# A change to a kernel

A Trainium2 kernel in raw Bass. Each change is traced through the code before it is run; then its result is given, and at the end why.

## The inputs

The reference program's inputs, by name, type and shape:

~~~text
x: float32 [32, 64, 1024]
itok_B_0_15: int32 [32]
L0_cond_weights: float32 [16, 64, 64]
L0_ffn_w: float32 [1024, 1024]
L0_ffn_b: float32 [1024]
L1_cond_weights: float32 [16, 64, 64]
L1_ffn_q_weight: int32 [1024, 1024]
L1_ffn_q_scale: float32 [16384]
L1_ffn_bias: float32 [1024]
L1_ffn_lora_A: float32 [8, 1024]
L1_ffn_lora_B: float32 [1024, 8]
~~~

## The kernel

This version passes the check below.

~~~python
from contextlib import ExitStack
import numpy as np
import concourse.bass as bass
from concourse import mybir
F32 = mybir.dt.float32
F32R = mybir.dt.float32r
I32 = mybir.dt.int32
I8 = mybir.dt.int8
ALU = mybir.AluOpType
ACT = mybir.ActivationFunctionType
P = 128
BANK = 512
THRESHOLD = 0.05
LORA_SCALING = 32.0 / 8.0
NF4_LEVELS = [-1.0, -0.6961928009986877, -0.5250730514526367, -0.39491748809814453,
              -0.28444138169288635, -0.18477343022823334, -0.09105003625154495, 0.0,
              0.07958029955625534, 0.16093020141124725, 0.24611230194568634, 0.33791524171829224,
              0.44070982933044434, 0.5626170039176941, 0.7229568362236023, 1.0]
NF4_ZERO = 7
def line_through(a, level_a, b, level_b):
    f = np.float32
    want = (f(level_a), f(level_b))
    def near(v):
        up = down = f(v)
        yield up
        for _ in range(200):
            up, down = np.nextafter(up, f(9)), np.nextafter(down, f(-9))
            yield up
            yield down
    for slope in near((float(level_b) - float(level_a)) / (b - a)):
        for offset in near(float(level_a) - a * float(slope)):
            if all(f(q * float(slope) + float(offset)) == w for q, w in zip((a, b), want)):
                return float(slope), float(offset)
    raise ValueError("no such line")
def nf4_lines():
    lv = [np.float32(x) for x in NF4_LEVELS]
    z = NF4_ZERO
    above = [line_through(k, lv[z + k], k + 1, lv[z + k + 1]) for k in (1, 3, 5, 7)]
    below = [line_through(-k, -lv[z - k], -k - 1, -lv[z - k - 1]) for k in (1, 3, 5)]
    below.append((-0.5, 1.0 - 0.5 * z))
    for q in range(16):
        d = q - z
        up = max(0.0, *(np.float32(d * s + o) for s, o in above))
        down = max(0.0, *(np.float32(d * s + o) for s, o in below))
        assert np.float32(up) - np.float32(down) == lv[q]
    return above, below
def build(nc, x, itok, mix0, w0, b0, mix1, q_weight, q_scale, b1, lora_a, lora_b, out):
    B, C, T = x.shape
    NCOND = mix0.shape[0]
    G = q_scale.shape[0] * 64 // T // T * (T // 64)
    R = lora_a.shape[0]
    NT = B * C // P
    KB = T // P
    NH = T // BANK
    HB = KB // NH
    ND = KB * NH
    GH = G // NH
    NL = 4
    NC = NL - 1
    LR = 2
    assert C * 2 == P and NH == 2 and ND == NT and G == 16 and R == 8
    above, below = nf4_lines()
    x_v = x.rearrange("(t s) c f -> t (s c) f", s=2)
    out_v = out.rearrange("(t s) c f -> t (s c) f", s=2)
    w0_v = w0.rearrange("(k p) o -> k p o", p=P)
    q_v = q_weight.rearrange("(o p) (h i) -> o h p i", p=P, h=NH)
    scale_v = q_scale.rearrange("(o p g) -> p o g", p=P, g=G)
    lora_b_v = lora_b.rearrange("(o p) r -> p o r", p=P)
    with ExitStack() as ctx:
        def sb(name, shape, dt):
            return ctx.enter_context(nc.sbuf_tensor(name, shape, dt))
        def ps(name, shape):
            return ctx.enter_context(nc.psum_tensor(name, shape, F32))
        def sem(name):
            return ctx.enter_context(nc.semaphore(name))
        X = sb("X", [P, NT, T], F32)
        xin = sb("xin", [P, 2, T], F32)
        T0 = sb("T0", [P, KB, T], F32R)
        Wh = sb("Wh", [P, KB, T], F32R)
        Wl = sb("Wl", [P, KB, T], F32R)
        hh = sb("hh", [P, 2, KB, P], F32R)
        hl = sb("hl", [P, 2, KB, P], F32R)
        ys = sb("ys", [P, BANK], F32)
        yh = sb("yh", [P, NH, BANK], F32R)
        yl = sb("yl", [P, NH, BANK], F32R)
        col_scale = sb("col_scale", [P, T], F32)
        bias = sb("bias", [P, T], F32)
        mix_raw = sb("mix_raw", [P, P], F32)
        mix_h = sb("mix_h", [P, 2, P], F32R)
        mix_l = sb("mix_l", [P, 2, P], F32R)
        loraA = sb("loraA", [P, T], F32R)
        loraB = sb("loraB", [P, T], F32R)
        scales = sb("scales", [P, KB, G], F32)
        ident = sb("ident", [P, P], F32)
        q_raw = sb("q_raw", [P, BANK], I32)
        q_mid = sb("q_mid", [P, 2, BANK], I8)
        side_p = sb("side_p", [P, 2, BANK], F32)
        side_n = sb("side_n", [P, BANK], F32)
        tok = sb("tok", [1, B], I32)
        def w_raw(k):
            return X[:, NT - KB + k, :]
        ones = X[:, 7, 0:P]
        a_raw = X[:, 6, :]
        b_wide = X[:, 5, :].rearrange("p (o r) -> p o r", o=KB)
        b_raw = X[:, 4, 0:KB * R].rearrange("p (o r) -> p o r", o=KB)
        xT = [ps(f"xT{h}", [P, HB, P]) for h in range(NH)]
        acc = [ps(f"acc{n}", [P, BANK]) for n in range(NH)]
        z = ps("z", [P, BANK])
        wT = ps("wT", [P, HB, P])
        line = [ps(f"line{j}", [P, BANK]) for j in range(LR)]
        wT_flat = wT[:, :, :].rearrange("p b c -> p (b c)")
        xT_flat = xT[1][:, :, :].rearrange("p b c -> p (b c)")
        z_last = [z[:, :], xT[0][:, :, :].rearrange("p b c -> p (b c)"), xT_flat]
        NP = 2
        PART = BANK // NP
        acc_part = [acc[1][:, 0:PART], line[0][:, 0:PART]]
        z_part = [z[:, 0:PART], wT_flat[:, 0:PART]]
        col_sum = [wT_flat, xT_flat]
        s_tok = sem("s_tok")
        s_xin = [sem(f"s_xin{k}") for k in range(2)]
        s_win = [sem(f"s_win{k}") for k in range(KB)]
        s_mixin = sem("s_mixin")
        s_b0 = sem("s_b0")
        s_b1 = sem("s_b1")
        s_scales = sem("s_scales")
        s_ain = sem("s_ain")
        s_bin = sem("s_bin")
        s_qin = sem("s_qin")
        s_out = sem("s_out")
        s_zero = sem("s_zero")
        s_ident = sem("s_ident")
        s_fill = sem("s_fill")
        s_settled = sem("s_settled")
        s_xb = sem("s_xb")
        s_xT = sem("s_xT")
        s_hh = sem("s_hh")
        s_hl = sem("s_hl")
        s_acc = sem("s_acc")
        s_ys = sem("s_ys")
        s_yh = sem("s_yh")
        s_ylt0 = sem("s_ylt0")
        s_yl0 = sem("s_yl0")
        s_yl1 = sem("s_yl1")
        s_mixh = sem("s_mixh")
        s_mixl = sem("s_mixl")
        s_z = sem("s_z")
        s_zs = sem("s_zs")
        s_res = sem("s_res")
        s_neg = sem("s_neg")
        s_T0 = sem("s_T0")
        s_sign = sem("s_sign")
        s_abs = sem("s_abs")
        s_abs2 = sem("s_abs2")
        s_sum = sem("s_sum")
        s_colsum = sem("s_colsum")
        s_colscale = sem("s_colscale")
        s_ah = sem("s_ah")
        s_al = sem("s_al")
        s_b4 = sem("s_b4")
        s_bT = sem("s_bT")
        s_loraB = sem("s_loraB")
        s_qmid = sem("s_qmid")
        s_line = sem("s_line")
        s_max = sem("s_max")
        s_lev = sem("s_lev")
        s_wn = sem("s_wn")
        s_wT = sem("s_wT")
        s_Wh = sem("s_Wh")
        s_Wl = sem("s_Wl")
        LAST = 2 * NT - 1
        abs_order = [k ^ 1 for k in range(KB)]
        def need(eng, s, v):
            if not isinstance(v, int) or v > 0:
                eng.wait_ge(s, v)
        def tile_of(g, layer):
            return X[:, bass.ds(g - layer * NT, 1), :].rearrange("p a f -> p (a f)")
        def half_of(g, layer, n):
            return tile_of(g, layer)[:, n * BANK:(n + 1) * BANK]
        def exists(g):
            return not isinstance(g, int) or 0 <= g <= LAST
        def layer_of(g, layer):
            return g // NT if isinstance(g, int) else layer
        def has_piece(d, layer):
            return 0 <= d < ND if isinstance(d, int) else layer == 0
        def steps(eng, one, loop, start=None, last=None):
            for layer in range(2):
                first = layer * NT
                if start and layer == 0:
                    start()
                else:
                    one(first, 0, layer)
                    one(first + 1, 1, layer)
                with eng.Fori(first // 2 + 1, (first + NT) // 2 - 1) as i:
                    loop["i"] = i
                    for parity in range(2):
                        one(2 * i + parity, parity, layer)
                one(first + NT - 2, 0, layer)
                if last and layer == 1:
                    last()
                else:
                    one(first + NT - 1, 1, layer)
        def half_index(g, off, parity, loop):
            if isinstance(g, int):
                return (g + off) // 2
            return loop["i"] + (parity + off) // 2
        block = ctx.enter_context(nc.Block())
        @block.sync
        def _(sp):
            loop = {}
            def load_x(g, parity, layer):
                need(sp, s_xT, NH * (g - 1))
                need(sp, s_xb, g - 1)
                if layer == 0:
                    src = x_v[bass.ds(g, 1)].rearrange("a p f -> p (a f)")
                else:
                    sp.wait_ge(s_res, NH * (g - NT + 1))
                    src = tile_of(g, layer)
                sp.dma_start(xin[:, parity, :], src).then_inc(s_xin[parity], 16)
            def load_mix(g, layer):
                need(sp, s_mixl, g)
                table = mix1 if layer else mix0
                for s in range(2):
                    c = sp.value_load(tok[0:1, bass.ds(2 * (g - layer * NT) + s, 1)],
                                      min_val=0, max_val=NCOND - 1)
                    sp.dma_start(mix_raw[s * C:(s + 1) * C, s * C:(s + 1) * C],
                                 table[bass.ds(c, 1)].rearrange("a c d -> c (a d)")
                                 ).then_inc(s_mixin, 16)
            def load_q(d, o, parity):
                need(sp, s_qmid, d)
                sp.dma_start(q_raw[:, :], q_v[bass.ds(o, 1), parity].rearrange("a p i -> p (a i)")
                             ).then_inc(s_qin, 16)
            def store(g):
                sp.wait_ge(s_res, NH * (g + 1))
                sp.dma_start(out_v[bass.ds(g - NT, 1)].rearrange("a p f -> p (a f)"),
                             tile_of(g, 1)).then_inc(s_out, 16)
            load_x(0, 0, 0)
            for k in range(KB):
                sp.dma_start(w_raw(k), w0_v[k]).then_inc(s_win[k], 16)
                if k == 1:
                    sp.dma_start(tok[:, :], itok.rearrange("(a b) -> a b", a=1)).then_inc(s_tok, 16)
            load_x(1, 1, 0)
            load_q(0, 0, 0)
            sp.wait_ge(s_tok, 16)
            sp.wait_ge(s_fill, 4)
            load_mix(0, 0)
            for r in range(4):
                sp.dma_start(a_raw[32 * r:32 * r + R, :], lora_a).then_inc(s_ain, 16)
            sp.dma_start(scales[:, :, :], scale_v).then_inc(s_scales, 16)
            def one(g, parity, layer):
                if exists(g + 2):
                    load_x(g + 2, parity, layer_of(g + 2, layer))
                if layer == 0 and isinstance(g, int) and g == NT - 2:
                    sp.wait_ge(s_xb, NT)
                    sp.dma_start(bias[:, :], b1.rearrange("(a f) -> a f", a=1).to_broadcast([P, T])
                                 ).then_inc(s_b1, 16)
                if exists(g + 1):
                    load_mix(g + 1, layer_of(g + 1, layer))
                if layer == 0 and not (isinstance(g, int) and g + 1 >= ND):
                    load_q(g + 1, half_index(g, 1, parity, loop), 1 - parity)
                if layer == 1 and not (isinstance(g, int) and g - 2 < NT):
                    store(g - 2)
            steps(sp, one, loop)
            store(LAST - 1)
            done = 0
            for j, width in enumerate([BANK] + [PART] * NP):
                sp.wait_ge(s_res, NH * LAST + 1 + j)
                sp.dma_start(out_v[NT - 1][:, done:done + width],
                             tile_of(LAST, 1)[:, done:done + width]).then_inc(s_out, 16)
                done += width
            sp.wait_ge(s_out, 16 * (NT + NP))
        @block.gpsimd
        def _(pool):
            loop = {}
            def settle():
                pool.sem_inc(s_settled, 1)
            def add_bias(g, parity, layer):
                pool.wait_ge(s_xin[parity], 16 * ((g // 2 if isinstance(g, int) else loop["gi"])
                                                  + 1))
                if isinstance(g, int) and g == 0:
                    pool.wait_ge(s_b0, 16)
                if isinstance(g, int) and g == NT:
                    pool.wait_ge(s_b1, 16)
                settle()
                pool.tensor_tensor(tile_of(g, layer), xin[:, parity, :], bias[:, :], ALU.add
                                   ).then_inc(s_xb, 1)
            def low_y(g, n):
                pool.wait_ge(s_yh, NH * g + n + 1)
                settle()
                pool.tensor_tensor(yl[:, n, :], ys[:, :], yh[:, n, :].bitcast(F32), ALU.subtract
                                   ).then_inc(s_yl0, 1)
            def weight(d, parity, o):
                lev = side_p[:, parity, :]
                pool.wait_ge(s_max, 2 * NC * (d + 1))
                settle()
                pool.tensor_tensor(lev, lev, side_n[:, :], ALU.subtract).then_inc(s_lev, 1)
                pool.wait_ge(s_lev, d + 1)
                settle()
                sc = scales[:, bass.ds(o, 1), parity * GH:(parity + 1) * GH].rearrange(
                    "p a g -> p (a g)").unsqueeze(2).to_broadcast([P, GH, BANK // GH])
                lev3 = lev.rearrange("p (g i) -> p g i", g=GH)
                pool.tensor_tensor(lev3, lev3, sc, ALU.mult).then_inc(s_wn, 1)
            pool.memset(ident[:, :], 0.0).then_inc(s_zero, 1)
            pool.wait_ge(s_zero, 1)
            pool.affine_select(out=ident[:, :], in_=ident[:, :], compare_op=ALU.not_equal, fill=1.0,
                               base=0, pattern=[[-1, P]], channel_multiplier=1).then_inc(s_ident, 1)
            add_bias(0, 0, 0)
            for j in range(1, KB - 1):
                pool.wait_ge(s_abs, j + 1)
                if j == KB - 2:
                    pool.wait_ge(s_abs2, 1)
                if j == 1:
                    pool.tensor_tensor(col_scale[:, :], w_raw(abs_order[0]), w_raw(abs_order[1]),
                                       ALU.add).then_inc(s_sum, 1)
                else:
                    pool.wait_ge(s_sum, j - 1)
                    pool.tensor_tensor(col_scale[:, :], col_scale[:, :], w_raw(abs_order[j]),
                                       ALU.add).then_inc(s_sum, 1)
            pool.wait_ge(s_scales, 16)
            def one(g, parity, layer):
                if exists(g + 1):
                    loop["gi"] = half_index(g, 1, parity, loop)
                    add_bias(g + 1, 1 - parity, layer_of(g + 1, layer))
                if isinstance(g, int) and g == 0:
                    pool.wait_ge(s_xb, 2)
                    pool.wait_ge(s_ah, 1)
                    pool.tensor_tensor(loraA[64:P, :], a_raw[64:P, :], loraA[64:P, :].bitcast(F32),
                                       ALU.subtract).then_inc(s_al, 1)
                    pool.wait_ge(s_al, 1)
                if layer == 0:
                    if not (isinstance(g, int) and g == 0):
                        low_y(g, 0)
                    weight(g, parity, half_index(g, 0, parity, loop))
                    if not (isinstance(g, int) and g == 0):
                        low_y(g, 1)
            steps(pool, one, loop)
        @block.scalar
        def _(act):
            loop = {}
            def high_x(g, parity):
                for h in range(NH):
                    act.wait_ge(s_xT, NH * g + h + 1)
                    if h == 0:
                        need(act, s_acc, NH * (g - 1))
                    act.activation(hh[:, parity, h * HB:(h + 1) * HB, :], xT[h][:, :, :], ACT.Copy
                                   ).then_inc(s_hh, 1)
            def high_mix(g, parity):
                act.wait_ge(s_mixin, 32 * (g + 1))
                need(act, s_z, NH * (g - 1))
                act.activation(mix_h[:, parity, :], mix_raw[:, :], ACT.Copy).then_inc(s_mixh, 1)
            def high_y(g, n, layer):
                m = NH * g + n
                need(act, s_z, m - 1)
                if layer == 0 and not (isinstance(g, int) and g == 0):
                    act.wait_ge(s_ys, m - NH + 1)
                    src = ys[:, :]
                else:
                    act.wait_ge(s_acc, m + 1)
                    src = acc[n][:, :]
                act.activation(yh[:, n, :], src, ACT.Copy).then_inc(s_yh, 1)
            def lines(d, parity, start, stop):
                if start == 0:
                    act.wait_ge(s_qin, 16 * (d + 1))
                    need(act, s_line, 2 * NL * (d - 1))
                    act.activation(q_mid[:, parity, :], q_raw[:, :], ACT.Copy,
                                   bias=-float(NF4_ZERO)).then_inc(s_qmid, 1)
                    act.wait_ge(s_qmid, d + 1)
                for number in range(start, stop):
                    side, j = divmod(number, NL)
                    slope, offset = (above, below)[side][j]
                    if j == 0 and side == 0:
                        need(act, s_wT, d - 1)
                        dst = side_p[:, parity, :]
                    elif j == 0:
                        need(act, s_lev, d)
                        dst = side_n[:, :]
                    else:
                        c = NC * side + j - 1
                        need(act, s_max, 2 * NC * d + c - LR + 1)
                        if isinstance(d, int) and d == 0:
                            act.wait_ge(s_loraB, NH)
                        dst = line[c % LR][:, :]
                    act.activation(dst, q_mid[:, parity, :], ACT.Copy, scale=slope, bias=offset
                                   ).then_inc(s_line, 1)
            def high_w(d, parity, o):
                act.wait_ge(s_wT, d + 1)
                act.activation(Wh[:, parity * HB:(parity + 1) * HB, bass.ds(o * P, P)], wT[:, :, :],
                               ACT.Copy).then_inc(s_Wh, 1)
            act.dma_start(b_raw, lora_b_v).then_inc(s_bin, 16)
            act.dma_start(bias[:, :], b0.rearrange("(a f) -> a f", a=1).to_broadcast([P, T])
                          ).then_inc(s_b0, 16)
            high_x(0, 0)
            for k in abs_order:
                if k % 2:
                    act.wait_ge(s_win[k], 16)
                    act.activation(T0[:, k, :], w_raw(k), ACT.Sign).then_inc(s_sign, 1)
                    act.wait_ge(s_sign, k // 2 + 1)
                else:
                    act.wait_ge(s_T0, k + 1)
                act.activation(w_raw(k), w_raw(k), ACT.Abs).then_inc(s_abs, 1)
                if k == KB - 1:
                    high_x(1, 1)
            def start():
                for n in range(NH):
                    high_y(0, n, 0)
                high_x(2, 0)
                high_mix(0, 0)
                for h in range(NH):
                    act.wait_ge(s_bT, h + 1)
                    act.activation(loraB[:, h * BANK:(h + 1) * BANK], line[h][:, :], ACT.Copy
                                   ).then_inc(s_loraB, 1)
                lines(0, 0, 0, 3)
                act.wait_ge(s_ain, 64)
                act.activation(loraA[:, :], a_raw, ACT.Copy).then_inc(s_ah, 1)
                lines(0, 0, 3, 6)
                for n in range(NH):
                    act.wait_ge(s_colsum, n + 1)
                    act.activation(col_scale[:, n * BANK:(n + 1) * BANK], col_sum[n], ACT.Copy,
                                   scale=1.0 / T).then_inc(s_colscale, 1)
                lines(0, 0, 6, 8)
                high_mix(1, 1)
                lines(1, 1, 0, 1)
                high_y(1, 0, 0)
                lines(1, 1, 1, 6)
                high_w(0, 0, 0)
                lines(1, 1, 6, 8)
                high_y(1, 1, 0)
            def one(g, parity, layer):
                if exists(g + 1):
                    high_x(g + 1, 1 - parity)
                high_mix(g, parity)
                if layer == 0:
                    lines(g, parity, 0, 4)
                high_y(g, 0, layer)
                if layer == 0:
                    lines(g, parity, 4, 6)
                if has_piece(g - 1, layer):
                    high_w(g - 1, 1 - parity, half_index(g, -1, parity, loop))
                if layer == 0:
                    lines(g, parity, 6, 8)
                high_y(g, 1, layer)
            def last():
                high_mix(LAST, LAST % 2)
                high_y(LAST, 0, 1)
                for q in range(NP):
                    act.wait_ge(s_acc, NH * LAST + 2 + q)
                    act.wait_ge(s_z, NH * LAST)
                    act.activation(yh[:, 1, q * PART:(q + 1) * PART], acc_part[q], ACT.Copy
                                   ).then_inc(s_yh, 1)
            steps(act, one, loop, start, last)
        @block.vector
        def _(dve):
            loop = {}
            def low_mix(g, parity):
                dve.wait_ge(s_mixh, g + 1)
                dve.tensor_tensor(mix_l[:, parity, :], mix_raw[:, :],
                                  mix_h[:, parity, :].bitcast(F32), ALU.subtract
                                  ).then_inc(s_mixl, 1)
            def low_x(g, parity):
                for h in range(NH):
                    dve.wait_ge(s_hh, NH * g + h + 1)
                    blocks = slice(h * HB, (h + 1) * HB)
                    dve.tensor_tensor(hl[:, parity, blocks, :], xT[h][:, :, :],
                                      hh[:, parity, blocks, :].bitcast(F32), ALU.subtract
                                      ).then_inc(s_hl, 1)
            def leave_y(g, n, layer):
                m = NH * g + n
                if isinstance(g, int) and g == 0:
                    dve.wait_ge(s_yh, n + 1)
                    dve.tensor_tensor(yl[:, n, :], acc[n][:, :], yh[:, n, :].bitcast(F32),
                                      ALU.subtract).then_inc(s_ylt0, 1)
                elif layer == 0:
                    dve.wait_ge(s_acc, m + 1)
                    need(dve, s_yl0, m - NH)
                    if isinstance(g, int) and g == 1:
                        dve.wait_ge(s_colscale, n + 1)
                    dve.tensor_tensor(ys[:, :], acc[n][:, :],
                                      col_scale[:, n * BANK:(n + 1) * BANK], ALU.mult
                                      ).then_inc(s_ys, 1)
                else:
                    dve.wait_ge(s_yh, m + 1)
                    dve.tensor_tensor(yl[:, n, :], acc[n][:, :], yh[:, n, :].bitcast(F32),
                                      ALU.subtract).then_inc(s_yl1, 1)
            def result(g, n, layer, bank=z[:, :]):
                dve.wait_ge(s_z, NH * g + n + 1)
                dve.wait_ge(s_xb, g + 1)
                t = half_of(g, layer, n)
                dve.tensor_tensor(t, t, bank, ALU.add).then_inc(s_res, 1)
            def scale_z(n):
                dve.wait_ge(s_z, n + 1)
                dve.wait_ge(s_colscale, n + 1)
                dve.tensor_tensor(z[:, :], z[:, :], col_scale[:, n * BANK:(n + 1) * BANK],
                                  ALU.mult).then_inc(s_zs, 1)
                dve.wait_ge(s_zs, n + 1)
            def maxima(d, parity, start, stop):
                for c in range(start, stop):
                    side, j = divmod(c, NC)
                    dst = side_n[:, :] if side else side_p[:, parity, :]
                    dve.wait_ge(s_line, 2 * NL * d + NL * side + j + 2)
                    if j == 0:
                        ins = dve.scalar_tensor_tensor(dst, dst, 0.0, line[c % LR][:, :],
                                                       ALU.max, ALU.max)
                    else:
                        dve.wait_ge(s_max, 2 * NC * d + c)
                        ins = dve.tensor_tensor(dst, dst, line[c % LR][:, :], ALU.max)
                    ins.then_inc(s_max, 1)
            def low_w(d, parity, o):
                dve.wait_ge(s_Wh, d + 1)
                part = (slice(None), slice(parity * HB, (parity + 1) * HB), bass.ds(o * P, P))
                dve.tensor_tensor(Wl[part], wT[:, :, :], Wh[part].bitcast(F32), ALU.subtract
                                  ).then_inc(s_Wl, 1)
            for where, value in ((X[:, 5, :], 0.0), (mix_raw[:, :], 0.0), (ones, 1.0),
                                 (a_raw, 0.0)):
                dve.memset(where, value).then_inc(s_fill, 1)
            dve.wait_ge(s_bin, 16)
            dve.wait_ge(s_fill, 1)
            dve.tensor_scalar(b_raw, b_raw, LORA_SCALING, None, ALU.mult).then_inc(s_b4, 1)
            dve.wait_ge(s_b4, 1)
            for c in (0, 64):
                dve.tensor_copy(b_wide[:, :, c:c + R].bitcast(F32R), b_raw).then_inc(s_b4, 1)
            dve.wait_ge(s_b4, 3)
            for c in (32, 96):
                dve.tensor_tensor(b_wide[:, :, c:c + R], b_raw, b_wide[:, :, 0:R],
                                  ALU.subtract).then_inc(s_b4, 1)
            for k in range(KB):
                if k % 2:
                    dve.wait_ge(s_abs, k)
                    dve.scalar_tensor_tensor(T0[:, k, :], w_raw(k), THRESHOLD,
                                             T0[:, k, :].bitcast(F32), ALU.is_ge, ALU.mult
                                             ).then_inc(s_T0, 1)
                else:
                    dve.wait_ge(s_win[k], 16)
                    dve.tensor_scalar(T0[:, k, :], w_raw(k), -THRESHOLD, None, ALU.is_le
                                      ).then_inc(s_neg, 1)
                    dve.wait_ge(s_neg, k // 2 + 1)
                    dve.scalar_tensor_tensor(T0[:, k, :], w_raw(k), THRESHOLD,
                                             T0[:, k, :].bitcast(F32), ALU.is_ge, ALU.subtract
                                             ).then_inc(s_T0, 1)
                if k == 0:
                    low_x(0, 0)
            low_x(1, 1)
            def start():
                for n in range(NH):
                    leave_y(0, n, 0)
                dve.wait_ge(s_abs, KB)
                dve.tensor_tensor(w_raw(abs_order[-2]), w_raw(abs_order[-2]),
                                  w_raw(abs_order[-1]), ALU.add).then_inc(s_abs2, 1)
                low_x(2, 0)
                low_mix(0, 0)
                maxima(0, 0, 0, 4)
                leave_y(1, 0, 0)
                maxima(0, 0, 4, 6)
                scale_z(0)
                result(0, 0, 0)
                low_mix(1, 1)
                maxima(1, 1, 0, 4)
                low_w(0, 0, 0)
                maxima(1, 1, 4, 6)
                leave_y(1, 1, 0)
                scale_z(1)
            def one(g, parity, layer):
                if exists(g - 2):
                    result(g - 2, 1, layer_of(g - 2, layer))
                if exists(g + 1):
                    low_x(g + 1, 1 - parity)
                low_mix(g, parity)
                if layer == 0:
                    maxima(g, parity, 0, 1)
                leave_y(g, 0, layer)
                if layer == 0:
                    maxima(g, parity, 1, 2)
                if exists(g - 1):
                    result(g - 1, 0, layer_of(g - 1, layer))
                if layer == 0:
                    maxima(g, parity, 2, 4)
                if has_piece(g - 1, layer):
                    low_w(g - 1, 1 - parity, half_index(g, -1, parity, loop))
                if layer == 0:
                    maxima(g, parity, 4, 6)
                leave_y(g, 1, layer)
            def low_part(q):
                dve.wait_ge(s_yh, NH * LAST + 2 + q)
                cols = slice(q * PART, (q + 1) * PART)
                dve.tensor_tensor(yl[:, 1, cols], acc_part[q], yh[:, 1, cols].bitcast(F32),
                                  ALU.subtract).then_inc(s_yl1, 1)
            def result_part(q):
                dve.wait_ge(s_z, NH * LAST + 2 + q)
                t = half_of(LAST, 1, 1)[:, q * PART:(q + 1) * PART]
                dve.tensor_tensor(t, t, z_part[q], ALU.add).then_inc(s_res, 1)
            def last():
                result(LAST - 2, 1, 1)
                low_mix(LAST, LAST % 2)
                leave_y(LAST, 0, 1)
                result(LAST - 1, 0, 1, z_last[0])
                result(LAST - 1, 1, 1, z_last[1])
                low_part(0)
                result(LAST, 0, 1, z_last[2])
                low_part(1)
                result_part(0)
                result_part(1)
            steps(dve, one, loop, start, last)
        @block.tensor
        def _(pe):
            loop = {}
            def turn_x(g, parity):
                pe.wait_ge(s_xin[parity], 16 * ((g // 2 if isinstance(g, int) else loop["gi"]) + 1))
                need(pe, s_hl, NH * g)
                for k in range(KB):
                    mm = pe.transpose(xT[k // HB][:, k % HB, :], xin[:, parity, k * P:(k + 1) * P],
                                      ident[:, :])
                    if k % HB == HB - 1:
                        mm.then_inc(s_xT, 1)
            def main(g, n, parity, layer, bank=None, cols=None):
                bank = acc[n][:, :] if bank is None else bank
                cols = slice(n * BANK, (n + 1) * BANK) if cols is None else cols
                before = layer_of(g - 1, layer)
                if isinstance(g, int) and g == 1:
                    pe.wait_ge(s_ylt0, n + 1)
                elif before == 0:
                    pe.wait_ge(s_ys, NH * (g - 2) + n + 1)
                else:
                    pe.wait_ge(s_yl1, NH * (g - 1 - NT) + n + 1)
                if n == 0:
                    pe.wait_ge(s_hl, NH * (g + 1))
                if layer == 0:
                    terms = [(hh, T0), (hl, T0)]
                else:
                    terms = [(hh, Wh), (hl, Wh), (hh, Wl)]
                for k in range(KB):
                    if isinstance(g, int) and g == NT and k % HB == 0:
                        pe.wait_ge(s_Wl, ND // NH * (n + 1) - 1 + k // HB)
                    for j, (a, b) in enumerate(terms):
                        mm = pe.matmul(bank, a[:, parity, k, :], b[:, k, cols],
                                       start=(k == 0 and j == 0),
                                       stop=(k == KB - 1 and j == len(terms) - 1))
                mm.then_inc(s_acc, 1)
            def main_first():
                pe.wait_ge(s_hl, NH)
                for k in range(KB):
                    if k == KB - 2:
                        turn_x(1, 1)
                    pe.wait_ge(s_T0, k + 1)
                    for n in range(NH):
                        for a in (hh, hl):
                            mm = pe.matmul(acc[n][:, :], a[:, 0, k, :],
                                           T0[:, k, n * BANK:(n + 1) * BANK],
                                           start=(k == 0 and a is hh),
                                           stop=(k == KB - 1 and a is hl))
                        if k == KB - 1:
                            mm.then_inc(s_acc, 1)
            def mix(g, n, parity, layer, bank=None):
                m = NH * g + n
                if bank is None:
                    need(pe, s_res, m)
                    bank = z[:, :]
                if isinstance(g, int) and g == 0:
                    pe.wait_ge(s_ylt0, n + 1)
                elif layer == 0:
                    pe.wait_ge(s_yl0, m - NH + 1)
                else:
                    pe.wait_ge(s_yl1, m - NH * NT + 1)
                if n == 0:
                    pe.wait_ge(s_mixl, g + 1)
                mix_terms(bank, parity, n, slice(0, BANK))
            def mix_terms(bank, parity, n, cols):
                terms = [(mix_h, yh), (mix_h, yl), (mix_l, yh)]
                for j, (a, b) in enumerate(terms):
                    mm = pe.matmul(bank, a[:, parity, :], b[:, n, cols], start=(j == 0),
                                   stop=(j == len(terms) - 1))
                mm.then_inc(s_z, 1)
            def turn_w(d, parity, o):
                pe.wait_ge(s_wn, d + 1)
                need(pe, s_Wl, d)
                for j in range(HB):
                    k = parity * HB + j
                    pe.matmul(wT[:, j, :], side_p[:, parity, j * P:(j + 1) * P], ident[:, :],
                              is_transpose=True, start=True, stop=False)
                    mm = pe.matmul(wT[:, j, :], loraA[:, k * P:(k + 1) * P],
                                   loraB[:, bass.ds(o * P, P)], start=False, stop=True)
                mm.then_inc(s_wT, 1)
            pe.wait_ge(s_ident, 1)
            turn_x(0, 0)
            pe.wait_ge(s_b4, 5)
            for o in range(KB):
                mm = pe.transpose(line[o // HB][:, o % HB * P:(o % HB + 1) * P], b_wide[:, o, :],
                                  ident[:, :])
                if o % HB == HB - 1:
                    mm.then_inc(s_bT, 1)
            def start():
                main_first()
                turn_x(2, 0)
                main(1, 0, 1, 0)
                pe.wait_ge(s_sum, KB - 2)
                pe.wait_ge(s_fill, 3)
                pe.wait_ge(s_hl, NH * 3)
                for n in range(NH):
                    pe.matmul(col_sum[n], ones, col_scale[:, n * BANK:(n + 1) * BANK],
                              start=True, stop=True).then_inc(s_colsum, 1)
                mix(0, 0, 0, 0)
                main(1, 1, 1, 0)
                mix(0, 1, 0, 0)
                pe.wait_ge(s_colscale, NH)
                pe.wait_ge(s_loraB, NH)
                pe.wait_ge(s_al, 1)
                turn_w(0, 0, 0)
            def one(g, parity, layer):
                if exists(g + 1):
                    loop["gi"] = half_index(g, 1, parity, loop)
                    turn_x(g + 1, 1 - parity)
                main(g, 0, parity, layer)
                if exists(g - 1):
                    mix(g - 1, 0, 1 - parity, layer_of(g - 1, layer))
                if has_piece(g - 1, layer):
                    turn_w(g - 1, 1 - parity, half_index(g, -1, parity, loop))
                main(g, 1, parity, layer)
                if exists(g - 1):
                    mix(g - 1, 1, 1 - parity, layer_of(g - 1, layer))
            def last():
                parity = LAST % 2
                main(LAST, 0, parity, 1)
                mix(LAST - 1, 0, 1 - parity, 1)
                mix(LAST - 1, 1, 1 - parity, 1, z_last[1])
                for q in range(NP):
                    main(LAST, 1, parity, 1, acc_part[q],
                         slice(BANK + q * PART, BANK + (q + 1) * PART))
                    if q == 0:
                        mix(LAST, 0, parity, 1, z_last[2])
                pe.wait_ge(s_res, NH * (LAST - 1) + 1)
                for q in range(NP):
                    pe.wait_ge(s_yl1, NH * (LAST - NT) + 2 + q)
                    mix_terms(z_part[q], parity, 1, slice(q * PART, (q + 1) * PART))
            steps(pe, one, loop, start, last)
def kernel(**inputs):
    import numpy as _np
    import concourse.bacc as _bacc
    from concourse import mybir as _mybir
    from concourse.bass_utils import run_bass_kernel_spmd as _run
    names = ["x", "itok_B_0_15", "L0_cond_weights", "L0_ffn_w", "L0_ffn_b", "L1_cond_weights",
             "L1_ffn_q_weight", "L1_ffn_q_scale", "L1_ffn_bias", "L1_ffn_lora_A", "L1_ffn_lora_B"]
    nc = _bacc.Bacc("TRN2", target_bir_lowering=False, num_devices=1, dynamic_dma_scratch_size=1024)
    arrays, args = {}, []
    for name in names:
        a = _np.ascontiguousarray(inputs[name])
        arrays[f"in_{name}"] = a
        args.append(nc.dram_tensor(f"in_{name}", a.shape, _mybir.dt.from_np(a.dtype),
                                   kind="ExternalInput").ap())
    shape = arrays["in_x"].shape
    args.append(nc.dram_tensor("out_0", shape, _mybir.dt.float32, kind="ExternalOutput").ap())
    build(nc, *args)
    r = _run(nc, [arrays], core_ids=[0])
    return r.results[0]["out_0"]
~~~

## The check

Each version is built for the chip and then run in the instruction-level simulator with its race detector on. The run must end, and the outputs must be finite and agree with the reference within bounds. A version can fail by a data race, a semaphore race, a deadlock, NaN or inf, wrong values, a read of memory that it has not written, or a refusal by the build. The simulator fills memory that was never written with NaN and refuses most reads of bytes that still belong to an earlier tile.

## Change 1, to the kernel above

~~~diff
--- before.py
+++ after.py
@@ -326,12 +326,12 @@
                     pool.tensor_tensor(loraA[64:P, :], a_raw[64:P, :], loraA[64:P, :].bitcast(F32),
                                        ALU.subtract).then_inc(s_al, 1)
                     pool.wait_ge(s_al, 1)
-                if layer == 0:
-                    if not (isinstance(g, int) and g == 0):
-                        low_y(g, 0)
+                if layer == 0 and not (isinstance(g, int) and g == 0):
+                    low_y(g, 0)
+                if layer == 0:
                     weight(g, parity, half_index(g, 0, parity, loop))
-                    if not (isinstance(g, int) and g == 0):
-                        low_y(g, 1)
+                if layer == 0 and not (isinstance(g, int) and g == 0):
+                    low_y(g, 1)
             steps(pool, one, loop)
         @block.scalar
         def _(act):
@@ -433,11 +433,11 @@
                 high_y(g, 0, layer)
                 if layer == 0:
                     lines(g, parity, 4, 6)
+                if layer == 0:
+                    lines(g, parity, 6, 8)
+                high_y(g, 1, layer)
                 if has_piece(g - 1, layer):
                     high_w(g - 1, 1 - parity, half_index(g, -1, parity, loop))
-                if layer == 0:
-                    lines(g, parity, 6, 8)
-                high_y(g, 1, layer)
             def last():
                 high_mix(LAST, LAST % 2)
                 high_y(LAST, 0, 1)
@@ -572,11 +572,11 @@
                     result(g - 1, 0, layer_of(g - 1, layer))
                 if layer == 0:
                     maxima(g, parity, 2, 4)
+                if layer == 0:
+                    maxima(g, parity, 4, 6)
+                leave_y(g, 1, layer)
                 if has_piece(g - 1, layer):
                     low_w(g - 1, 1 - parity, half_index(g, -1, parity, loop))
-                if layer == 0:
-                    maxima(g, parity, 4, 6)
-                leave_y(g, 1, layer)
             def low_part(q):
                 dve.wait_ge(s_yh, NH * LAST + 2 + q)
                 cols = slice(q * PART, (q + 1) * PART)
@@ -709,11 +709,13 @@
                 main(g, 0, parity, layer)
                 if exists(g - 1):
                     mix(g - 1, 0, 1 - parity, layer_of(g - 1, layer))
-                if has_piece(g - 1, layer):
+                if has_piece(g - 1, layer) and isinstance(g, int) and g == NT:
                     turn_w(g - 1, 1 - parity, half_index(g, -1, parity, loop))
                 main(g, 1, parity, layer)
                 if exists(g - 1):
                     mix(g - 1, 1, 1 - parity, layer_of(g - 1, layer))
+                if has_piece(g - 1, layer) and not (isinstance(g, int) and g == NT):
+                    turn_w(g - 1, 1 - parity, half_index(g, -1, parity, loop))
             def last():
                 parity = LAST % 2
                 main(LAST, 0, parity, 1)
~~~

### Trace

1. The diff by hunk:
   - Pool `one`: the `layer == 0` block is split into three conditions around `low_y` and `weight`. It touches `yl`, `side_p`, s_yl0, s_lev, s_wn.
   - ACT `one`: `high_w(g-1)` moves behind `lines(g, 6, 8)` and `high_y(g, 1)`. It touches `wT`, `Wh`, s_wT, s_Wh.
   - DVE `one`: `low_w(g-1)` moves behind `maxima(g, 4, 6)` and `leave_y(g, 1)`. It touches `wT`, `Wh`, `Wl`, s_Wl.
   - PE `one`: `turn_w(g-1)` moves behind `main(g, 1)` and `mix(g-1, 1)`, except at g == NT, where it keeps its place. It touches `wT`, s_wn, s_Wl, s_wT.

2. Pool hunk. For g = 0 the result is `weight` alone; for other layer 0 pieces it is `low_y(g,0)`, `weight`, `low_y(g,1)`; layer 1 gives nothing. The emitted sequence is the same as before. Closed.

3. Constants. `BANK` is 512, NH == 2, so T = 1024, KB = 8, HB = 4, and ND = 16 = NT. `start` covers g = 0 and 1; the loop `Fori(1, 7)` covers g = 2 to 13; then g = 14, 15, 16 are emitted as integers. Piece 0 is handled in `start`, unchanged on ACT, DVE and PE.

4. First trip, g = 2. PE issues `turn_x(3)`, `main(2,0)`, `mix(1,0)`, `main(2,1)`, `mix(1,1)`, `turn_w(1)`. Can `mix(1,1)` wait on something behind `turn_w(1)`? It needs s_res 3 and s_yl0 2. DVE gives s_res 3 by `result(1,0)` in its own g = 2 trip, before `leave_y(2,1)`; Pool gives s_yl0 2 by `low_y(1,1)` at g = 1. Neither needs piece 1's transpose. ACT's `high_y(2,1)` needs s_ys 4, and DVE's `leave_y(2,1)` needs s_acc 6 from `main(2,1)`, already ahead of `turn_w(1)`. ACT then meets `act.wait_ge(s_wT, d + 1)` with 2, and DVE meets s_Wh 2. No cycle here.

5. Middle trips. At g = 3, ACT's `need(act, s_wT, d - 1)` asks for 2, which `turn_w(1)` supplies at the end of PE's g = 2 trip. `turn_w(2)` needs s_Wl 2, supplied by `low_w(1)` at the end of DVE's g = 2 trip. The write of `wT` is therefore behind the last reader of the preceding piece, and `Wl` subtraction is behind s_Wh. `side_p` is rewritten only after s_wT for the piece of equal parity. Both memory suspicions close on `need(pe, s_Wl, d)` and the s_wT wait. At g = 15 the same order handles piece 14, leaving s_Wl at 15.

6. Trip g = 16, the layer boundary. `has_piece(15, 1)` is true for the integer 15. PE takes the first branch: after `main(16,0)` and `mix(15,0)` it issues `turn_w(15)`, then `main(16,1)`. `main(16,0)` waits for s_Wl 8 // 1 - 1 + k//HB, that is 7 and then 8, both already met. `turn_w(15)` needs s_wn 16 and s_Wl 15, also reachable. s_wT reaches 16.

7. `main(16,1)` is the question: who delivers its s_Wl values? `pe.wait_ge(s_Wl, ND // NH * (n + 1) - 1 + k // HB)` gives 8*2 - 1 = 15 at k = 0 and 16 at k = 4. The last increment, 16, can come only from `low_w(15)`. Its `mm.then_inc(s_acc, 1)` comes after k = 7, so s_acc cannot pass 33 until s_Wl is 16.

8. On DVE at g = 16, `low_w(15)` now follows `leave_y(16, 1, 1)`. That takes the layer 1 branch, `dve.wait_ge(s_yh, m + 1)` with m = 33, so s_yh 34.

9. On ACT, s_yh 34 is the increment of `high_y(16, 1, 1)`. Layer 1 takes `act.wait_ge(s_acc, m + 1)`, s_acc 34, which is the increment of `main(16,1)`. ACT's own `high_w(15)`, needed by `low_w(15)` for s_Wh 16, is behind that same wait.

10. Could any other increment break the ring? s_Wl is incremented only in `low_w`, once for each piece, and s_acc only by the `main` variants. PE is stopped at the k = 4 wait with `main(16,1)` unfinished. ACT is stopped at s_acc 34 and DVE at s_yh 34. Keeping `turn_w(15)` early on PE delivers s_wT 16 but neither consumer reaches it. The ring follows.

11. Remaining places. Later layer 1 trips have no piece, so nothing else moved. The operands are unchanged, and there is no growth in space or new engine access. No earlier unordered access appeared in steps 4 and 5.

12. Forecast: layer 0 proceeds, then at g = 16 PE waits for s_Wl 16, DVE for s_yh 34 and ACT for s_acc 34, each held by the next. This depends on program order and counts alone, so it occurs on every schedule and the run hangs.

Verdict before the run: it deadlocks (chance of passing: 2 in 100).

### Result

The version deadlocked.

~~~text
DeadlockException: Deadlock detected!
simulate(): machine quiescent with 31 timeline(s) still parked — deadlock:
  core 0 I-1214: parked on SemWait { wait: SyncWait { sync_type: semaphore, id: 135, ant_name: Some("s_z"), wait_mode: sem_ge_imm, wait_value: Some(32), wait_reg: None }, receive_overhead_ns: 4 }
  core 0 I-1748: parked on SemWait { wait: SyncWait { sync_type: semaphore, id: 129, ant_name: Some("s_yh"), wait_mode: sem_ge_imm, wait_value: Some(34), wait_reg: None }, receive_overhead_ns: 7 }
  core 0 I-2456: parked on SemWait { wait: SyncWait { sync_type: semaphore, id: 158, ant_name: Some("s_Wl"), wait_mode: sem_ge_imm, wait_value: Some(16), wait_reg: None }, receive_overhead_ns: 29 }
[cut]
~~~

## Trying a fix

Steps 7 to 9 found the ring: s_Wl 16 is PE's wait in `main(16,1)`, s_yh 34 DVE's in `leave_y(16,1)`. ACT stops earlier than step 9 says: s_z 32 precedes s_acc 34 in `high_y(16,1)`, and `mix(15,1)` follows `main(16,1)`. The remaining parked lines are cut.

~~~diff
--- before.py
+++ after.py
@@ -436,6 +436,8 @@
                 if layer == 0:
                     lines(g, parity, 6, 8)
+                if has_piece(g - 1, layer) and isinstance(g, int) and g == NT:
+                    high_w(g - 1, 1 - parity, half_index(g, -1, parity, loop))
                 high_y(g, 1, layer)
-                if has_piece(g - 1, layer):
+                if has_piece(g - 1, layer) and not (isinstance(g, int) and g == NT):
                     high_w(g - 1, 1 - parity, half_index(g, -1, parity, loop))
             def last():
@@ -575,6 +577,8 @@
                 if layer == 0:
                     maxima(g, parity, 4, 6)
+                if has_piece(g - 1, layer) and isinstance(g, int) and g == NT:
+                    low_w(g - 1, 1 - parity, half_index(g, -1, parity, loop))
                 leave_y(g, 1, layer)
-                if has_piece(g - 1, layer):
+                if has_piece(g - 1, layer) and not (isinstance(g, int) and g == NT):
                     low_w(g - 1, 1 - parity, half_index(g, -1, parity, loop))
             def low_part(q):
~~~

At g == NT, `turn_w(15)` gives s_wT 16, `high_w(15)` gives s_Wh 16 and `low_w(15)` gives s_Wl 16, all ahead of the waits that depend on `main(16,1)`. Each piece still gets one increment per semaphore. The other trips keep the deferred order, and the message shows that PE already reached g = 16 through them. A data race hidden by the hang is the remaining risk; the s_Wl and s_wT waits still guard `wT` and `side_p`, so passing is very likely. Chance of passing: 95 in 100.

The patched version passed the check.

The run confirms that the ring is gone and that the deferred order in trips 2 to 15 passes the check; the patched version was not run on a chip. The patch cures the fault. It gives up the later place of `high_w` and `low_w` at `g == NT` only, as the change already did for `turn_w`. The two hunks were not tested apart. The printed code shows no other place to mend.

## Why change 1 failed

The rule that decides the case lies in the code: on an in-order engine stream, an increment must not stand behind a wait that depends on it. Before the change `high_w` stood ahead of `high_y(g, 1, layer)` and `low_w` ahead of `leave_y(g, 1, layer)`. By program order both are needed at g = 16: either one left late keeps a ring (each alone not run).

The Trainium skill's page on debugging hangs lists unsatisfiable semaphore waits as a cause of hangs, so a chip would likely hang too (not run).

The trace in hindsight. The forecast of a deadlock was right, and steps 7 and 8 decided it.

Step 10 is false in "ACT is stopped at s_acc 34", and step 12 repeats it with "ACT for s_acc 34". `high_y` first executes `need(act, s_z, m - 1)`, with m = 33, so ACT stops at s_z 32. Step 9 is true but incomplete: it does not list this earlier wait. The ring closes on PE either way.

The first result settles that the run reaches the boundary and stops there. The patched version passed with the later order kept in layer 0, which agrees with steps 4 and 5, so only the trip at `g == NT` needed the earlier places.

To carry over. When a produce step is moved later on an in-order engine stream, compute the exact semaphore count that its consumers wait for, at loop and layer boundaries too, and check whether any wait now ahead of the producer depends on that consumer or on work queued behind it. List every wait in each helper in order, since the first unmet one is where the engine stops.
